# A change to a kernel

A Trainium2 kernel in Tile for eight cores. Each change is traced through the code before it is run; then its result is given, and at the end why.

## The inputs

From the reference program:

~~~python
kernel_name = 'mk_adj_preln_d1_adj_r2_a017d9'
_drawn_inputs = setup_float32
def setup_float32(seed: int=0):
    np.random.seed(seed)
    _w = jnp.asarray
    def _rec_inputs():
        import jax
        import jax.numpy as jnp
        _gk = jax.random.key(0)
        x = -0.0002928 + 1 * jax.random.normal(jax.random.fold_in(_gk, 1), (8192, 256), jnp.float32)
        _w = (1.0 + jnp.arange(8192, dtype=jnp.float32)) ** (-0.5)
        _w = _w / _w.mean()
        _pij = jnp.clip(0.000244141 * _w[:, None] * _w[None, :], 0.0, 1.0)
        _a = jax.random.uniform(jax.random.fold_in(_gk, 2), (8192, 8192)) < _pij
        _a = jnp.logical_or(_a, jnp.eye(8192, dtype=bool))
        _af = _a.astype(jnp.float32)
        _af = _af * jax.random.uniform(jax.random.fold_in(_gk, 3), (8192, 8192), jnp.float32, 0.05, 1)
        adj = _af
        return (x, adj)
    x, adj = _rec_inputs()
    def _L0_gnn_setup():
        import jax, jax.numpy as jnp
        import numpy as np
        EPS = 1e-08
        key = jax.random.key(0)
        k1, k2, k3, k4 = jax.random.split(key, 4)
        N, IN, OUT = (4096, 256, 256)
        x = jax.random.normal(k1, (N, IN), dtype=jnp.float32)
        adj = jax.random.uniform(k2, (N, N), dtype=jnp.float32)
        W = jax.random.normal(k3, (OUT, IN), dtype=jnp.float32) * (1.0 / np.sqrt(IN))
        b = jax.random.normal(k4, (OUT,), dtype=jnp.float32) * 0.01
        return {'x': x, 'adj': adj, 'W': W, 'b': b}
    _L0_gnn_all = _L0_gnn_setup()
    _L0_gnn_in = {k: v for k, v in _L0_gnn_all.items() if k in ('W', 'b')}
    del _L0_gnn_all
    return {'x': x, 'adj': adj, 'L0_gnn_W': _L0_gnn_in['W'], 'L0_gnn_b': _L0_gnn_in['b']}
def setup_float32(seed=0):
    import zlib
    import numpy as np
    out = dict(_drawn_inputs(seed))
    spreads = {}
    factors = {'L0_gnn_b': 7.393}
    for name, (base, spread) in spreads.items():
        noise = np.random.default_rng([zlib.crc32(name.encode()), seed]).standard_normal(out[name].shape)
        drawn = base * np.exp(spread * noise) if base else spread * noise
        out[name] = jnp.asarray(drawn.astype(out[name].dtype))
    for name, factor in factors.items():
        out[name] = (out[name] * factor).astype(out[name].dtype)
    return out
def setup_inputs():
    return {k: jnp.asarray(v).astype(jnp.bfloat16) for k, v in setup_float32(0).items()}
~~~

## The kernel

This version passes the check below.

~~~python
from concourse import mybir
import concourse.bass as bass
from concourse.masks import make_identity
BF = mybir.dt.bfloat16
F32 = mybir.dt.float32
AF = mybir.ActivationFunctionType
ALU = mybir.AluOpType
ENG = mybir.EngineType
D = 256
NK = 8
NU = 16
NSEND = 2 * NU + NK
GROUP = [list(range(8))]
def input_shard_spec():
    rows = (("core_a", "core_b", "hbm"), None)
    return {"adj": rows, "x": rows}
def plan():
    t_load = [5.7 + (u > 0) * 0.8 + 3.2 * u + 0.75 * max(0, u - 1) for u in range(NU)]
    t_deg = [t + 4.3 for t in t_load]
    t_z = [t + 3.5 for t in t_deg]
    t_tr = [t + 4.2 for t in t_load]
    todo = {m: list(range(NU)) for m in range(NK)}
    begun = set()
    items = [[] for _ in range(NU + 1)]
    t, nxt, c = 0.0, 0, 0.535
    while any(todo.values()):
        while nxt < NU and t_deg[nxt] <= t + 0.5 * c:
            t = max(t, t_deg[nxt]) + 0.2
            nxt += 1
        best = None
        for m in range(NK):
            if not todo[m] or t_tr[2 * m + 1] > t or (m % 2 and m - 1 not in begun):
                continue
            u = todo[m][0]
            if t_z[u] > t:
                continue
            left = len(todo[m]) if nxt < NU or t < t_z[NU - 1] else 1000 - m
            if best is None or left > best[0]:
                best = (left, m, u)
        if best is None:
            t += 0.1
            continue
        _, m, u = best
        todo[m].pop(0)
        begun.add(m)
        items[nxt].append((m, u))
        t += c
    return items
def kernel(tc, ins, outs):
    nc = tc.nc
    adj, x, W, bvec = ins["adj"], ins["x"], ins["L0_gnn_W"], ins["L0_gnn_b"]
    out = outs[0]
    obuf = nc.dram_tensor("obuf", [NK, 8, 128, D], BF)
    items = plan()
    with tc.sbuf_pool(name="res", bufs=1) as res, \
         tc.sbuf_pool(name="natp", bufs=3) as natp, \
         tc.sbuf_pool(name="junkp", bufs=1) as junkp, \
         tc.sbuf_pool(name="work", bufs=2) as work, \
         tc.psum_pool(name="accp", bufs=1) as accp, \
         tc.psum_pool(name="psp", bufs=1) as psp, \
         tc.manual_schedule(engines={ENG.PE, ENG.DVE, ENG.Activation, ENG.SP, ENG.Pool}):
        adjT = [res.tile([128, 32, 128], F32, name=f"adjT{k}") for k in range(NK)]
        adjB = [t[:].bitcast(BF).rearrange("p b (i t) -> p b i t", t=2) for t in adjT]
        zr = [res.tile([128, 2, 2, D], BF, name=f"zr{u}") for u in range(NU)]
        acc = [accp.tile([128, 2, D], F32, name=f"acc{m}") for m in range(4)]
        xh = [res.tile([128, 4, D], BF, name=f"x{h}") for h in range(2)]
        xs = [xh[k // 4][:, k % 4] for k in range(NK)]
        z0s = [res.tile([128, D], BF, name=f"z0_{k}") for k in range(NK)]
        dis = res.tile([128, NK], F32, name="dis")
        nats = []
        def load_unit(u):
            nat = natp.tile([128, 2, 2048], BF, name="nat")
            nats.append(nat)
            for a in range(4):
                nc.sync.dma_start(
                    out=nat[32 * a:32 * a + 32],
                    in_=adj[64 * u:64 * u + 64, 2048 * a:2048 * a + 2048].rearrange("(I i) j -> i I j", i=32))
        x_v = x[:, :].rearrange("(h k p) d -> h p k d", p=128, k=4)
        w_nat = res.tile([128, 2, D], BF, name="w_nat")
        b_bc = res.tile([128, D], BF, name="b_bc")
        nc.sync.dma_start(out=xh[0][:], in_=x_v[0])
        nc.scalar.dma_start(out=w_nat[:], in_=W[:, :].rearrange("(o p) d -> p o d", p=128))
        load_unit(0)
        nc.sync.dma_start(out=xh[1][:], in_=x_v[1])
        load_unit(1)
        load_unit(2)
        nc.sync.dma_start(out=b_bc[:], in_=bvec[:].unsqueeze(0).to_broadcast([128, D]))
        eps5 = res.tile([128, 1], F32, name="eps5")
        nc.vector.memset(eps5[:], 1e-5)
        eps8 = res.tile([128, 1], F32, name="eps8")
        nc.vector.memset(eps8[:], 1e-8)
        warm = res.tile([128, 1], F32, name="warm")
        nc.scalar.activation(warm[:], eps5[:], AF.Sqrt)
        ident = res.tile([128, 128], BF, name="ident")
        make_identity(nc, ident[:])
        m32 = res.tile([128, 32], F32, name="m32")
        nc.vector.tensor_reduce(m32[:], ident[:].rearrange("p (b i) -> p i b", b=4),
                                axis=mybir.AxisListType.X, op=ALU.add)
        wT = res.tile([128, 2, D], BF, name="wT")
        wps = psp.tile([128, 2, D], BF, name="tp")
        for ii in range(2):
            for o in range(2):
                nc.tensor.transpose(wps[:, ii, 128 * o:128 * o + 128], w_nat[:, o, 128 * ii:128 * ii + 128], ident[:])
        nc.scalar.copy(wT[:], wps[:])
        rstd = [res.tile([128, 4], F32, name=f"rstd{h}") for h in range(2)]
        mv = [res.tile([128, 4, 2], F32, name=f"mv{h}") for h in range(2)]
        def stats(h):
            st = work.tile([128, 4, 6], F32, name="st", bufs=1)
            for k in range(4):
                nc.vector.bn_stats(st[:, k], xh[h][:, k])
            for k in range(4):
                nc.vector.bn_aggr(mv[h][:, k], st[:, k])
            nc.scalar.activation(rstd[h][:], mv[h][:, :, 1], AF.Sqrt, bias=eps5[:], scale=1.0)
            nc.vector.reciprocal(rstd[h][:], rstd[h][:])
        ys, yTs, zps = {}, {}, {}
        def prep_y(k):
            ys[k] = work.tile([128, D], BF, name="y", bufs=4)
            nc.vector.tensor_scalar(ys[k][:], xs[k], mv[k // 4][:, k % 4, 0:1], 0.0, op0=ALU.subtract, op1=ALU.max)
        def prep_t(p):
            tp = psp.tile([128, 2, 2, 128], BF, name="tp")
            for j in range(2):
                for ii in range(2):
                    nc.tensor.transpose(tp[:, j, ii], ys[2 * p + j][:, 128 * ii:128 * ii + 128], ident[:])
            yTs[p] = work.tile([128, 2, 2, 128], BF, name="yT")
            nc.scalar.copy(yTs[p][:], tp[:])
        def prep_m(p):
            zps[p] = psp.tile([128, 2, D], F32, name="zp", bufs=2)
            for j in range(2):
                for ii in range(2):
                    nc.tensor.matmul(zps[p][:, j], lhsT=yTs[p][:, j, ii], rhs=wT[:, ii], start=ii == 0, stop=ii == 1)
        def prep_z(p):
            for j in range(2):
                k = 2 * p + j
                nc.scalar.activation(z0s[k][:], zps[p][:, j], AF.Copy, scale=rstd[k // 4][:, k % 4:k % 4 + 1])
        stats(0)
        for k in range(4):
            prep_y(k)
        prep_t(0)
        prep_t(1)
        prep_m(0)
        prep_m(1)
        prep_z(0)
        started = [False] * NK
        def unit_product(m, u):
            bank = acc[m // 2]
            for b in range(2):
                for t in range(2):
                    st_ = (m % 2 == 0) and not started[m]
                    started[m] = True
                    nc.tensor.matmul(bank[:, m % 2], lhsT=adjB[m][:, 2 * u + b, :, t], rhs=zr[u][:, b, t],
                                     start=st_, stop=u == NU - 1 and b == 1 and t == 1, skip_group_check=True)
        with tc.collective(replica_groups=GROUP, shared_outs=[z[:] for z in zr] + [obuf[:]], sems=NU + NK + 1) as cc:
            sems = cc.sems
            def finish(m):
                nc.gpsimd.tensor_tensor(out=xs[m], in0=xs[m], in1=b_bc[:], op=ALU.add)
                nc.vector.scalar_tensor_tensor(out=xs[m], in0=acc[m // 2][:, m % 2], scalar=dis[:, m:m + 1],
                                               in1=xs[m], op0=ALU.mult, op1=ALU.add)
                n = cc.remote_dma_broadcast_einops(obuf[m], xs[m], remote_sem=sems[NU + m], local_sem=sems[NU + NK],
                                                   repeat="R p f -> S R p f")
                cc.wait_inc(sems[NU + m], n, acquire=[obuf[m]])
                nc.sync.dma_start(
                    out=out[:, :].rearrange("(R m c p) d -> m c R p d", R=8, m=NK, c=16)[m],
                    in_=obuf[m].rearrange("R (c p) d -> c R p d", c=16))
            done = [0] * NK
            def products(lst):
                for m, u in lst:
                    unit_product(m, u)
                    done[m] += 1
                    if done[m] == NU:
                        finish(m)
            for u in range(NU):
                k, h = u // 2, u % 2
                nat = nats[u]
                pa = work.tile([128, 2], F32, name="pa")
                pd = work.tile([128, 1], F32, name="pd")
                ja = junkp.tile([128, 2048], mybir.dt.uint8, name="ja")
                nc.scalar.activation(ja[:], nat[:, 0], AF.Copy, accum_out=pa[:, 0:1])
                ja = junkp.tile([128, 2048], mybir.dt.uint8, name="ja")
                nc.scalar.activation(ja[:, 0:1024], nat[:, 1, 0:1024], AF.Copy, accum_out=pa[:, 1:2])
                jd = junkp.tile([128, 1024], BF, name="jd")
                nc.vector.tensor_scalar(jd[:], nat[:, 1, 1024:], 1.0, None, op0=ALU.mult, op1=ALU.add,
                                        accum_out=pd[:])
                for I in range(2):
                    src = nat[:, I].bitcast(F32).rearrange("p (h b q) -> p b h q", h=2, q=16)
                    nc.vector.transpose(adjT[k][:, :, 64 * h + 32 * I:64 * h + 32 * I + 32], src)
                if u + 3 < NU:
                    load_unit(u + 3)
                if u == 0:
                    stats(1)
                    for kk in range(4, NK):
                        prep_y(kk)
                products(items[u])
                if h == 0:
                    dp = psp.tile([128, 1], F32, name="dp")
                b0 = 64 * h
                nc.tensor.matmul(dp[b0:b0 + 32], lhsT=m32[:], rhs=pa[:, 0:1], start=True, stop=True)
                nc.tensor.matmul(dp[b0 + 32:b0 + 64], lhsT=m32[:], rhs=pa[:, 1:2], start=True, stop=False)
                nc.tensor.matmul(dp[b0 + 32:b0 + 64], lhsT=m32[:], rhs=pd[:], start=False, stop=True)
                sq = work.tile([128, 1], F32, name="sq")
                nc.scalar.activation(sq[b0:b0 + 64], dp[b0:b0 + 64], AF.Sqrt, bias=eps8[b0:b0 + 64], scale=1.0)
                nc.vector.reciprocal(dis[b0:b0 + 64, k:k + 1], sq[b0:b0 + 64])
                z = z0s[k]
                nc.vector.tensor_scalar(z[b0:b0 + 64], z0s[k][b0:b0 + 64], dis[b0:b0 + 64, k:k + 1], None,
                                        op0=ALU.mult)
                n = 0
                for t in range(2):
                    n += cc.remote_dma_broadcast_einops(
                        zr[u][:, :, t], z[b0 + t:b0 + 64:2], remote_sem=sems[u], local_sem=sems[NU + NK],
                        repeat="R (b q) f -> S (R q) b f", sizes=dict(q=16))
                cc.wait_inc(sems[u], n, acquire=[zr[u][:]])
                if u == 1:
                    prep_z(1)
                    prep_t(2)
                    prep_m(2)
                elif u == 2:
                    prep_t(3)
                    prep_m(3)
                elif u == 3:
                    prep_z(2)
                elif u == 4:
                    prep_z(3)
            products(items[NU])
            cc.wait_inc(sems[NU + NK], NSEND * nc.gpsimd.remote_dma_broadcast_local_sem_inc, block_collective=True)
~~~

## The check

Each version is built for the chip and then run in the instruction-level simulator with its race detector on. The run must end, and the outputs must be finite and agree with the reference within bounds. A version can fail by a data race, a semaphore race, a deadlock, NaN or inf, wrong values, a read of memory that it has not written, or a refusal by the build. The simulator fills memory that was never written with NaN and refuses most reads of bytes that still belong to an earlier tile. Tile gives a tile its slot at its first write; tiles of one tag take their slots in the order in which the code first writes them, while other ready work may be reordered; a deadlock over slots is found when the kernel is built. The race detector takes semaphore waits and drains, with what follows from them, as order. Queue order serves between TensorE's matmuls and transposes, except in the row-tile case below; on another engine it does not order a compute instruction's write after an earlier compute instruction's read, whatever the distance. It also counts as data races, when nothing orders them, two engines on one PSUM bank and 32-partition quadrant, reads included; two matmuls from different row tiles of one tiling mode into one bank and quadrant; and two Pool instructions in which different Q7 cores both read or both write the same 16 partitions, the cores being counted from each operand's start partition. A wait on an engine's compute instruction covers its earlier compute instructions. Most reads of SBUF or PSUM bytes last written under another tensor's name are refused, padding included.

## Change 1, to the kernel above

~~~diff
--- before.py
+++ after.py
@@ -1,6 +1,8 @@
 from concourse import mybir
 import concourse.bass as bass
 from concourse.masks import make_identity
+from concourse.libnrt import ArmIdentity, PhysicalAddress
+from concourse.replica_groups import get_dma_mask_from_physical
 BF = mybir.dt.bfloat16
 F32 = mybir.dt.float32
 AF = mybir.ActivationFunctionType
@@ -9,14 +11,14 @@
 D = 256
 NK = 8
 NU = 16
-NSEND = 2 * NU + NK
 GROUP = [list(range(8))]
+ARMS = 128
 def input_shard_spec():
     rows = (("core_a", "core_b", "hbm"), None)
     return {"adj": rows, "x": rows}
 def plan():
-    t_load = [5.7 + (u > 0) * 0.8 + 3.2 * u + 0.75 * max(0, u - 1) for u in range(NU)]
-    t_deg = [t + 4.3 for t in t_load]
+    t_load = [5.2 + (u > 0) * 0.4 + (u > 1) * 0.8 + 3.2 * u + 0.75 * max(0, u - 1) for u in range(NU)]
+    t_deg = [t + 4.5 for t in t_load]
     t_z = [t + 3.5 for t in t_deg]
     t_tr = [t + 4.2 for t in t_load]
     todo = {m: list(range(NU)) for m in range(NK)}
@@ -50,39 +52,41 @@
     nc = tc.nc
     adj, x, W, bvec = ins["adj"], ins["x"], ins["L0_gnn_W"], ins["L0_gnn_b"]
     out = outs[0]
-    obuf = nc.dram_tensor("obuf", [NK, 8, 128, D], BF)
     items = plan()
+    pid = nc.sync.partition_id()
+    phys = {ArmIdentity(k, n=ARMS).logical: k for k in range(ARMS)}
     with tc.sbuf_pool(name="res", bufs=1) as res, \
-         tc.sbuf_pool(name="natp", bufs=3) as natp, \
          tc.sbuf_pool(name="junkp", bufs=1) as junkp, \
          tc.sbuf_pool(name="work", bufs=2) as work, \
          tc.psum_pool(name="accp", bufs=1) as accp, \
          tc.psum_pool(name="psp", bufs=1) as psp, \
          tc.manual_schedule(engines={ENG.PE, ENG.DVE, ENG.Activation, ENG.SP, ENG.Pool}):
+        prep_pool = tc.sbuf_pool(name="prep", bufs=1)
+        prep = prep_pool.__enter__()
         adjT = [res.tile([128, 32, 128], F32, name=f"adjT{k}") for k in range(NK)]
         adjB = [t[:].bitcast(BF).rearrange("p b (i t) -> p b i t", t=2) for t in adjT]
         zr = [res.tile([128, 2, 2, D], BF, name=f"zr{u}") for u in range(NU)]
+        natb = [res.tile([128, 2, 2048], BF, name=f"nat{i}") for i in range(3)]
         acc = [accp.tile([128, 2, D], F32, name=f"acc{m}") for m in range(4)]
-        xh = [res.tile([128, 4, D], BF, name=f"x{h}") for h in range(2)]
-        xs = [xh[k // 4][:, k % 4] for k in range(NK)]
+        xh = [res.tile([128, 2, D], BF, name=f"x{h}") for h in range(4)]
+        xs = [xh[k // 2][:, k % 2] for k in range(NK)]
         z0s = [res.tile([128, D], BF, name=f"z0_{k}") for k in range(NK)]
         dis = res.tile([128, NK], F32, name="dis")
-        nats = []
         def load_unit(u):
-            nat = natp.tile([128, 2, 2048], BF, name="nat")
-            nats.append(nat)
             for a in range(4):
                 nc.sync.dma_start(
-                    out=nat[32 * a:32 * a + 32],
+                    out=natb[u % 3][32 * a:32 * a + 32],
                     in_=adj[64 * u:64 * u + 64, 2048 * a:2048 * a + 2048].rearrange("(I i) j -> i I j", i=32))
-        x_v = x[:, :].rearrange("(h k p) d -> h p k d", p=128, k=4)
-        w_nat = res.tile([128, 2, D], BF, name="w_nat")
+        x_v = x[:, :].rearrange("(h k p) d -> h p k d", p=128, k=2)
+        w_nat = prep.tile([128, 2, D], BF, name="w_nat")
         b_bc = res.tile([128, D], BF, name="b_bc")
         nc.sync.dma_start(out=xh[0][:], in_=x_v[0])
         nc.scalar.dma_start(out=w_nat[:], in_=W[:, :].rearrange("(o p) d -> p o d", p=128))
         load_unit(0)
         nc.sync.dma_start(out=xh[1][:], in_=x_v[1])
         load_unit(1)
+        nc.sync.dma_start(out=xh[2][:], in_=x_v[2])
+        nc.sync.dma_start(out=xh[3][:], in_=x_v[3])
         load_unit(2)
         nc.sync.dma_start(out=b_bc[:], in_=bvec[:].unsqueeze(0).to_broadcast([128, D]))
         eps5 = res.tile([128, 1], F32, name="eps5")
@@ -91,55 +95,68 @@
         nc.vector.memset(eps8[:], 1e-8)
         warm = res.tile([128, 1], F32, name="warm")
         nc.scalar.activation(warm[:], eps5[:], AF.Sqrt)
-        ident = res.tile([128, 128], BF, name="ident")
+        ident = prep.tile([128, 128], BF, name="ident")
         make_identity(nc, ident[:])
         m32 = res.tile([128, 32], F32, name="m32")
         nc.vector.tensor_reduce(m32[:], ident[:].rearrange("p (b i) -> p i b", b=4),
                                 axis=mybir.AxisListType.X, op=ALU.add)
-        wT = res.tile([128, 2, D], BF, name="wT")
+        wT = prep.tile([128, 2, D], BF, name="wT")
         wps = psp.tile([128, 2, D], BF, name="tp")
         for ii in range(2):
             for o in range(2):
                 nc.tensor.transpose(wps[:, ii, 128 * o:128 * o + 128], w_nat[:, o, 128 * ii:128 * ii + 128], ident[:])
         nc.scalar.copy(wT[:], wps[:])
-        rstd = [res.tile([128, 4], F32, name=f"rstd{h}") for h in range(2)]
-        mv = [res.tile([128, 4, 2], F32, name=f"mv{h}") for h in range(2)]
-        def stats(h):
-            st = work.tile([128, 4, 6], F32, name="st", bufs=1)
-            for k in range(4):
-                nc.vector.bn_stats(st[:, k], xh[h][:, k])
-            for k in range(4):
-                nc.vector.bn_aggr(mv[h][:, k], st[:, k])
-            nc.scalar.activation(rstd[h][:], mv[h][:, :, 1], AF.Sqrt, bias=eps5[:], scale=1.0)
-            nc.vector.reciprocal(rstd[h][:], rstd[h][:])
+        rstd = [res.tile([128, 2], F32, name=f"rstd{p}") for p in range(4)]
+        mv = [res.tile([128, 2, 2], F32, name=f"mv{p}") for p in range(4)]
+        st = [res.tile([128, 2, 6], F32, name=f"st{p}") for p in range(4)]
         ys, yTs, zps = {}, {}, {}
-        def prep_y(k):
-            ys[k] = work.tile([128, D], BF, name="y", bufs=4)
-            nc.vector.tensor_scalar(ys[k][:], xs[k], mv[k // 4][:, k % 4, 0:1], 0.0, op0=ALU.subtract, op1=ALU.max)
+        def prep_s(p):
+            for j in range(2):
+                nc.vector.bn_stats(st[p][:, j], xh[p][:, j])
+        def prep_r(p):
+            for j in range(2):
+                nc.vector.bn_aggr(mv[p][:, j], st[p][:, j])
+            nc.scalar.activation(rstd[p][:], mv[p][:, :, 1], AF.Sqrt, bias=eps5[:], scale=1.0)
+            nc.vector.reciprocal(rstd[p][:], rstd[p][:])
+        def prep_y(p):
+            for j in range(2):
+                k = 2 * p + j
+                ys[k] = prep.tile([128, D], BF, name="y", bufs=2)
+                nc.vector.tensor_scalar(ys[k][:], xs[k], mv[p][:, j, 0:1], 0.0, op0=ALU.subtract, op1=ALU.max)
         def prep_t(p):
             tp = psp.tile([128, 2, 2, 128], BF, name="tp")
             for j in range(2):
                 for ii in range(2):
                     nc.tensor.transpose(tp[:, j, ii], ys[2 * p + j][:, 128 * ii:128 * ii + 128], ident[:])
-            yTs[p] = work.tile([128, 2, 2, 128], BF, name="yT")
+            yTs[p] = prep.tile([128, 2, 2, 128], BF, name="yT")
             nc.scalar.copy(yTs[p][:], tp[:])
         def prep_m(p):
             zps[p] = psp.tile([128, 2, D], F32, name="zp", bufs=2)
             for j in range(2):
                 for ii in range(2):
                     nc.tensor.matmul(zps[p][:, j], lhsT=yTs[p][:, j, ii], rhs=wT[:, ii], start=ii == 0, stop=ii == 1)
-        def prep_z(p):
-            for j in range(2):
-                k = 2 * p + j
-                nc.scalar.activation(z0s[k][:], zps[p][:, j], AF.Copy, scale=rstd[k // 4][:, k % 4:k % 4 + 1])
-        stats(0)
-        for k in range(4):
-            prep_y(k)
+        def prep_z(k):
+            nc.scalar.activation(z0s[k][:], zps[k // 2][:, k % 2], AF.Copy, scale=rstd[k // 2][:, k % 2:k % 2 + 1])
+        prep_s(0)
+        prep_r(0)
+        prep_y(0)
         prep_t(0)
-        prep_t(1)
         prep_m(0)
-        prep_m(1)
         prep_z(0)
+        fill = {
+            0: [lambda: prep_s(1)],
+            1: [lambda: prep_z(1), lambda: prep_r(1), lambda: prep_y(1)],
+            2: [lambda: prep_t(1)],
+            3: [lambda: prep_m(1), lambda: prep_z(2), lambda: prep_s(2)],
+            4: [lambda: prep_r(2), lambda: prep_y(2)],
+            5: [lambda: prep_z(3), lambda: prep_t(2)],
+            6: [lambda: prep_m(2), lambda: prep_s(3)],
+            7: [lambda: prep_z(4), lambda: prep_r(3), lambda: prep_y(3)],
+            8: [lambda: prep_t(3)],
+            9: [lambda: prep_m(3), lambda: prep_z(5)],
+            10: [lambda: prep_z(6)],
+            11: [lambda: prep_z(7)],
+        }
         started = [False] * NK
         def unit_product(m, u):
             bank = acc[m // 2]
@@ -149,28 +166,11 @@
                     started[m] = True
                     nc.tensor.matmul(bank[:, m % 2], lhsT=adjB[m][:, 2 * u + b, :, t], rhs=zr[u][:, b, t],
                                      start=st_, stop=u == NU - 1 and b == 1 and t == 1, skip_group_check=True)
-        with tc.collective(replica_groups=GROUP, shared_outs=[z[:] for z in zr] + [obuf[:]], sems=NU + NK + 1) as cc:
+        with tc.collective(replica_groups=GROUP, shared_outs=[z[:] for z in zr], sems=NU + 1) as cc:
             sems = cc.sems
-            def finish(m):
-                nc.gpsimd.tensor_tensor(out=xs[m], in0=xs[m], in1=b_bc[:], op=ALU.add)
-                nc.vector.scalar_tensor_tensor(out=xs[m], in0=acc[m // 2][:, m % 2], scalar=dis[:, m:m + 1],
-                                               in1=xs[m], op0=ALU.mult, op1=ALU.add)
-                n = cc.remote_dma_broadcast_einops(obuf[m], xs[m], remote_sem=sems[NU + m], local_sem=sems[NU + NK],
-                                                   repeat="R p f -> S R p f")
-                cc.wait_inc(sems[NU + m], n, acquire=[obuf[m]])
-                nc.sync.dma_start(
-                    out=out[:, :].rearrange("(R m c p) d -> m c R p d", R=8, m=NK, c=16)[m],
-                    in_=obuf[m].rearrange("R (c p) d -> c R p d", c=16))
-            done = [0] * NK
-            def products(lst):
-                for m, u in lst:
-                    unit_product(m, u)
-                    done[m] += 1
-                    if done[m] == NU:
-                        finish(m)
             for u in range(NU):
                 k, h = u // 2, u % 2
-                nat = nats[u]
+                nat = natb[u % 3]
                 pa = work.tile([128, 2], F32, name="pa")
                 pd = work.tile([128, 1], F32, name="pd")
                 ja = junkp.tile([128, 2048], mybir.dt.uint8, name="ja")
@@ -185,11 +185,17 @@
                     nc.vector.transpose(adjT[k][:, :, 64 * h + 32 * I:64 * h + 32 * I + 32], src)
                 if u + 3 < NU:
                     load_unit(u + 3)
-                if u == 0:
-                    stats(1)
-                    for kk in range(4, NK):
-                        prep_y(kk)
-                products(items[u])
+                for m, v in items[u]:
+                    unit_product(m, v)
+                for f in fill.get(u, []):
+                    f()
+                if u == 12:
+                    prep_pool.__exit__(None, None, None)
+                    recv_pool = tc.sbuf_pool(name="recvp", bufs=1)
+                    recvp = recv_pool.__enter__()
+                    extra = [recvp.tile([128, 7, D], BF, name=f"extra{i}") for i in range(2)]
+                    for e in extra:
+                        nc.gpsimd.memset(e[:], 0.0)
                 if h == 0:
                     dp = psp.tile([128, 1], F32, name="dp")
                 b0 = 64 * h
@@ -205,19 +211,49 @@
                 n = 0
                 for t in range(2):
                     n += cc.remote_dma_broadcast_einops(
-                        zr[u][:, :, t], z[b0 + t:b0 + 64:2], remote_sem=sems[u], local_sem=sems[NU + NK],
+                        zr[u][:, :, t], z[b0 + t:b0 + 64:2], remote_sem=sems[u], local_sem=sems[NU],
                         repeat="R (b q) f -> S (R q) b f", sizes=dict(q=16))
                 cc.wait_inc(sems[u], n, acquire=[zr[u][:]])
-                if u == 1:
-                    prep_z(1)
-                    prep_t(2)
-                    prep_m(2)
-                elif u == 2:
-                    prep_t(3)
-                    prep_m(3)
-                elif u == 3:
-                    prep_z(2)
-                elif u == 4:
-                    prep_z(3)
-            products(items[NU])
-            cc.wait_inc(sems[NU + NK], NSEND * nc.gpsimd.remote_dma_broadcast_local_sem_inc, block_collective=True)
+            cc.wait_inc(sems[NU], 2 * NU * nc.gpsimd.remote_dma_broadcast_local_sem_inc, block_collective=True)
+        for m in range(NK):
+            nc.vector.tensor_tensor(out=xs[m], in0=xs[m], in1=b_bc[:], op=ALU.add)
+        recv = [natb[m // 2][:, m % 2, 0:7 * D].rearrange("p (r f) -> p r f", r=7) for m in range(6)] \
+            + [e[:] for e in extra]
+        with tc.collective(replica_groups=GROUP, shared_outs=[n[:] for n in natb] + [e[:] for e in extra],
+                           sems=NK + 1) as cc:
+            sems = cc.sems
+            done = [0] * NK
+            for lst in items[:NU]:
+                for m, v in lst:
+                    done[m] += 1
+            order = []
+            for m, v in items[NU]:
+                unit_product(m, v)
+                done[m] += 1
+                if done[m] == NU:
+                    order.append(m)
+                    nc.vector.scalar_tensor_tensor(out=xs[m], in0=acc[m // 2][:, m % 2], scalar=dis[:, m:m + 1],
+                                                   in1=xs[m], op0=ALU.mult, op1=ALU.add)
+            for arm in tc.SwitchCoreId([ENG.Pool], n=ARMS):
+                rank = arm.logical % 8
+                dst = phys[arm.logical - rank]
+                pa_ = ArmIdentity(dst, n=ARMS).pa
+                if rank:
+                    for m in order:
+                        mask = get_dma_mask_from_physical(int(arm), dst)
+                        cc.remote_dma(recv[m][:, rank - 1], xs[m], remote_sem=sems[m], local_sem=sems[NK],
+                                      pid=pa_.pnc, routing_id=pa_.rid, dma_engine_mask=mask)
+                    cc.wait_inc(sems[NK], NK * bin(mask).count("1"), block_collective=True)
+                else:
+                    n = 0
+                    for r in range(1, 8):
+                        n += bin(get_dma_mask_from_physical(phys[arm.logical + r], int(arm))).count("1")
+                    cc.wait_entry_barrier(synchronizes=[recv[order[0]]])
+                    for m in order:
+                        cc.wait_inc(sems[m], n, acquire=[recv[m]])
+            out_v = out[:, :].rearrange("(r m p) d -> m p r d", r=8, m=NK)
+            with tc.If(pid == 0):
+                for m in order:
+                    nc.sync.dma_start(out=out_v[m, :, 0], in_=xs[m])
+                    nc.sync.dma_start(out=out_v[m, :, 1:8], in_=recv[m])
+        recv_pool.__exit__(None, None, None)
~~~

### Trace

1. Hunks in order.
- Imports add `ArmIdentity`, `PhysicalAddress`, `get_dma_mask_from_physical`. `NSEND` goes, `ARMS = 128` comes, and `plan()` gets new times.
- `obuf` goes. `pid` and `phys` come. `natp` becomes three resident tiles `natb`, and a pool `prep` opens last.
- `xh` is four tiles of two blocks. `w_nat`, `ident`, `wT`, `y`, `yT` move to `prep`. Statistics run per pair.
- Preparation is spread over `fill`, trips 0 to 11. The first collective keeps 17 semaphores and loses `finish`.
- At `u == 12` `prep` closes, `recvp` opens, and two `extra` tiles are zeroed.
- After the first collective comes the bias add, then a second collective with 9 semaphores that gathers to rank 0. Core 0 alone writes `out`.

2. `plan()`. Is every `zr[v]` sent before it is read? Choosing (m, v) needs `t_z[v] <= t`, where t_z is t_deg + 3.5, so `nxt` has already passed v and the item runs in a trip above v. Is `adjT[m]` complete? `t_tr[2*m+1] <= t` means t_load + 4.2 <= t. Were 2m+1 equal to nxt+1, then t_load[nxt] would be at least 3.2 lower and t_deg[nxt] = t_load + 4.5 would already be passed. So 2m+1 <= nxt, and trip nxt transposes before its products. Closed by those two tests.

3. Each m's last item is v = 15, whose `t_z[15]` follows t_deg[15], so nxt is 16 there. All eight last items fall in `items[16]`. `done` from `items[:NU]` plus that loop therefore reaches 16 for every m, and `order` holds all eight values. The odd member of a bank still needs m-1 in `begun`, so only the even one carries `start`, before anything enters the bank.

4. SBUF bytes per partition, with small tiles padded to 32. adjT 131072, zr 32768, natb 24576, xh 4096, z0s 4096: 196608. b_bc 512, m32 128, dis and three scalars 128, rstd 128, mv 128, st 256: 197888. junkp 4096 gives 201984, and work 192 gives 202176. prep: 1024 + 256 + 1024 + 1024 + 1024 = 4352, total 206528. Later recvp: 2 x 3584 = 7168, total 209344. The Trainium skill's SBUF page gives about 208 KiB usable, 212992. Both phases fit.

5. PSUM: acc 4 banks, tp 1, zp 2, dp 1, eight in all, unchanged. The slots of `zp`: p=0 slot 0, p=1 slot 1 at trip 3, p=2 slot 0 at trip 6, p=3 slot 1 at trip 9. Readers of p=0 end at `prep_z(1)`, trip 1, and readers of p=1 at `prep_z(3)`, trip 5. Each later writer comes after the last reader, so no slot cycle arises.

6. Is `zps[p]` damaged by the second half's `start`? Half j=0 has finished both matmuls before j=1 starts. The start clears bits and not data, as the Trainium skill's PSUM page says, so half 0 survives.

7. `y`, two slots: pairs are written before the loop and at trips 1, 4, 7; transposed before the loop and at trips 2, 5, 8. `yT`, one slot: written before the loop and at 2, 5, 8; consumed before the loop and at 3, 6, 9. Every reuse follows its reader in code order, so manual order gives no cycle.

8. `z0s[k]` is needed at u = 2k. k=0 is made before the loop; k=1 at trip 1 (needed 2); k=2 at 3 (4); k=3 at 5 (6); k=4 at 7 (8); k=5 at 9 (10); k=6 at 10 (12); k=7 at 11 (14). Their `rstd` pairs come at trips 1, 4 and 7, and the statistics at 0, 3 and 6, before each use.

9. `natb[u % 3]`: `load_unit(u + 3)` is written after the activations, the `tensor_scalar` and the transposes of trip u, and refills that same tile. Trip 0 refills natb[0] with unit 3, trip 6 natb[0] with unit 9, trip 12 natb[0] with unit 15. Tile orders the DMA write after those reads.

10. Closing `prep` at u = 12: could anything use it later? `ident` ends at trip 8, `wT` at trip 9, `y` at 8, and `m32` lives in `res`. The pool was opened last, so its bytes are on top. The `memset` on Pool waits on reads that are complete by trip 9 and that depend on no later Pool work. `recv_pool` opens inside the first collective and closes after the second. Whether the builder objects to that nesting is not in the printed lines.

11. First collective's count: two broadcasts in each of 16 trips make 32, and the final wait is `2 * NU * ...local_sem_inc`. The former 40 held 8 sends of `obuf`, now gone along with their waits. `sems[NU]` is index 16 of 17. The count closes.

12. Bias add: `nc.vector.tensor_tensor` over `xs[m]` and `b_bc`, both SBUF from partition 0. It follows all `prep_y` reads of xs. The later `scalar_tensor_tensor` has one PSUM tensor input, within the limit of one. The same-engine write then read goes through Tile tiles, which order it. The value is dis*acc + x + b as before.

13. Receive buffers: m = 0..5 take `natb[m // 2][:, m % 2, 0:1792]`, m = 6, 7 take `extra`. Rank r writes slice r-1, 0 to 6, disjoint. Can a remote write land in rank 0's natb while unit 13, 14 or 15 is still being read? All three tiles are in `shared_outs`, and rank 0 has `wait_entry_barrier`. Only `recv[order[0]]` is named there, but the later `wait_inc`s follow on the same Pool queue. How the senders are held until rank 0 is ready is inside the collective and not printed; the passing kernel's `remote_dma_broadcast_einops` into shared tiles has no explicit barrier either, which is consistent but no proof.

14. Semaphores: each `sems[m]` is raised once by each of seven senders, and rank 0 waits for n, the sum of the seven mask populations. The sender waits `sems[NK]` for 8 times its own mask population; the mask depends only on (arm, dst), so all eight are equal. Each wait is for the complete total, so no partial total meets it. The Trainium skill's DMA page warns that two DMAs in flight sharing a semaphore can let an intermediate wait pass; neither wait here is intermediate.

15. Output: `"(r m p) d -> m p r d"` with r=8, m=8, p=128 gives 8192 rows, and row block r belongs to core r as in the old `R`. Slice 0 is core 0's `xs[m]`, slices 1:8 are `recv[m]`, in rank order. The read of `recv[m]` follows its `acquire`. Ranks 1 to 7 skip the reads by `tc.If(pid == 0)`, so their stale natb bytes never leave. They also leave `out` unwritten. Whether the check reads another core's `out` is not shown; were it read, it would be unwritten memory.

16. Weighing. No fault appears in space, slots, order, counts or indexing. The riskiest access is the remote write into rank 0's natb, closed as far as printed by `shared_outs`. Remaining doubt: how the senders are held, the pool nesting, and `out` on core 0 alone. The forecast is that it passes.

Verdict before the run: it passes the check (chance of passing: 69 in 100).

### Result

The version passed the check.

## Why change 1 passed

A near version read memory that it had not written, or went out of bounds:

~~~text
concourse.bass_interp.WorkerFailure: Worker process crashed during simulation: 4 (exit code 1), 5 (exit code 1), 7 (exit code 1)
Worker 4 raised RuntimeError: Attempt to read data for sbuf tensor extra0_1002 (id: 174) accessed memory that's potentially conflicting with
- w_nat_158 (line 80, id: 46)
- ident_184 (line 97, id: 51)
- wT_191 (line 102, id: 53)
- y_552 (line 123, 
~~~

From that version to this one:

~~~diff
--- before.py
+++ after.py
@@ -54,4 +54,5 @@
     out = outs[0]
     items = plan()
+    pid = nc.sync.partition_id()
     phys = {ArmIdentity(k, n=ARMS).logical: k for k in range(ARMS)}
     with tc.sbuf_pool(name="res", bufs=1) as res, \
@@ -191,4 +192,9 @@
                 if u == 12:
                     prep_pool.__exit__(None, None, None)
+                    recv_pool = tc.sbuf_pool(name="recvp", bufs=1)
+                    recvp = recv_pool.__enter__()
+                    extra = [recvp.tile([128, 7, D], BF, name=f"extra{i}") for i in range(2)]
+                    for e in extra:
+                        nc.gpsimd.memset(e[:], 0.0)
                 if h == 0:
                     dp = psp.tile([128, 1], F32, name="dp")
@@ -212,42 +218,42 @@
         for m in range(NK):
             nc.vector.tensor_tensor(out=xs[m], in0=xs[m], in1=b_bc[:], op=ALU.add)
-        with tc.sbuf_pool(name="recvp", bufs=1) as recvp:
-            extra = [recvp.tile([128, 7, D], BF, name=f"extra{i}") for i in range(2)]
-            recv = [natb[m // 2][:, m % 2, 0:7 * D].rearrange("p (r f) -> p r f", r=7) for m in range(6)] \
-                + [e[:] for e in extra]
-            with tc.collective(replica_groups=GROUP, shared_outs=[n[:] for n in natb] + [e[:] for e in extra],
-                               sems=NK + 1) as cc:
-                sems = cc.sems
-                done = [0] * NK
-                for lst in items[:NU]:
-                    for m, v in lst:
-                        done[m] += 1
-                order = []
-                for m, v in items[NU]:
-                    unit_product(m, v)
+        recv = [natb[m // 2][:, m % 2, 0:7 * D].rearrange("p (r f) -> p r f", r=7) for m in range(6)] \
+            + [e[:] for e in extra]
+        with tc.collective(replica_groups=GROUP, shared_outs=[n[:] for n in natb] + [e[:] for e in extra],
+                           sems=NK + 1) as cc:
+            sems = cc.sems
+            done = [0] * NK
+            for lst in items[:NU]:
+                for m, v in lst:
                     done[m] += 1
-                    if done[m] == NU:
-                        order.append(m)
-                        nc.vector.scalar_tensor_tensor(out=xs[m], in0=acc[m // 2][:, m % 2], scalar=dis[:, m:m + 1],
-                                                       in1=xs[m], op0=ALU.mult, op1=ALU.add)
-                for arm in tc.SwitchCoreId([ENG.Pool], n=ARMS):
-                    rank = arm.logical % 8
-                    dst = phys[arm.logical - rank]
-                    pa_ = ArmIdentity(dst, n=ARMS).pa
-                    if rank:
-                        for m in order:
-                            mask = get_dma_mask_from_physical(int(arm), dst)
-                            cc.remote_dma(recv[m][:, rank - 1], xs[m], remote_sem=sems[m], local_sem=sems[NK],
-                                          pid=pa_.pnc, routing_id=pa_.rid, dma_engine_mask=mask)
-                        cc.wait_inc(sems[NK], NK * bin(mask).count("1"), block_collective=True)
-                    else:
-                        n = 0
-                        for r in range(1, 8):
-                            n += bin(get_dma_mask_from_physical(phys[arm.logical + r], int(arm))).count("1")
-                        cc.wait_entry_barrier(synchronizes=[recv[order[0]]])
-                        for m in order:
-                            cc.wait_inc(sems[m], n, acquire=[recv[m]])
-                out_v = out[:, :].rearrange("(r m p) d -> m p r d", r=8, m=NK)
+            order = []
+            for m, v in items[NU]:
+                unit_product(m, v)
+                done[m] += 1
+                if done[m] == NU:
+                    order.append(m)
+                    nc.vector.scalar_tensor_tensor(out=xs[m], in0=acc[m // 2][:, m % 2], scalar=dis[:, m:m + 1],
+                                                   in1=xs[m], op0=ALU.mult, op1=ALU.add)
+            for arm in tc.SwitchCoreId([ENG.Pool], n=ARMS):
+                rank = arm.logical % 8
+                dst = phys[arm.logical - rank]
+                pa_ = ArmIdentity(dst, n=ARMS).pa
+                if rank:
+                    for m in order:
+                        mask = get_dma_mask_from_physical(int(arm), dst)
+                        cc.remote_dma(recv[m][:, rank - 1], xs[m], remote_sem=sems[m], local_sem=sems[NK],
+                                      pid=pa_.pnc, routing_id=pa_.rid, dma_engine_mask=mask)
+                    cc.wait_inc(sems[NK], NK * bin(mask).count("1"), block_collective=True)
+                else:
+                    n = 0
+                    for r in range(1, 8):
+                        n += bin(get_dma_mask_from_physical(phys[arm.logical + r], int(arm))).count("1")
+                    cc.wait_entry_barrier(synchronizes=[recv[order[0]]])
+                    for m in order:
+                        cc.wait_inc(sems[m], n, acquire=[recv[m]])
+            out_v = out[:, :].rearrange("(r m p) d -> m p r d", r=8, m=NK)
+            with tc.If(pid == 0):
                 for m in order:
                     nc.sync.dma_start(out=out_v[m, :, 0], in_=xs[m])
                     nc.sync.dma_start(out=out_v[m, :, 1:8], in_=recv[m])
+        recv_pool.__exit__(None, None, None)
~~~

The riskiest spot is the pair of `extra` tiles. They take the bytes that `prep` gives up, where `w_nat`, `ident`, `wT` and `y` lived. On ranks 1 to 7 nothing is ever received there, yet the near version let every core run `nc.sync.dma_start(out=out_v[m, :, 1:8], in_=recv[m])`. Its message shows this: workers 4, 5 and 7 crashed, and worker 4 was refused a read of `extra0_1002` because the bytes conflict with `w_nat_158`, `ident_184`, `wT_191` and `y_552`. That is the rule in the check: most reads of bytes last written under another tensor's name are refused.

Besides opening `recvp` earlier, at `u == 12`, this version changes two things. `with tc.If(pid == 0):` keeps the output reads to core 0, whose `recv[m]` has been filled by seven senders and acquired through `cc.wait_inc(sems[m], n, acquire=[recv[m]])`. `nc.gpsimd.memset(e[:], 0.0)` also writes every byte of both tiles under their own name, after `prep` closes at `u == 12`, when its last reader was `prep_m(3)` in trip 9. Either change alone would likely remove that refused read; not run separately.

The wait on `sems[m]` executes nothing by itself; it makes core 0's later reads of `recv[m]` wait for the count.

On a chip. No chip run of this version is shown, and a pass in the simulator leaves that open.

The trace in hindsight. The forecast was right. Steps 10 and 15 decided it: fresh `extra` bytes, and reads kept to `pid == 0`.

False words: step 13, "the later `wait_inc`s follow on the same Pool queue": these waits have no `block_collective`, so they execute nothing there and hold later accesses of `recv[m]`. Step 4, "junkp 4096 gives 201984": the tiles `ja` (2048) and `jd` (2048) do make 4096, so its sum stands. Step 2, "So 2m+1 <= nxt, and trip nxt transposes before its products" stands too.

Step 13's hold on senders and step 10's pool nesting rested on unprinted lines. The result settles, for the simulator, the nesting and `out` being written by core 0 alone.

To carry over. When a pool is reused for receive buffers that only one rank fills, check on every other rank who writes those bytes under the new name before any read, and whether the read is limited to the receiving rank.
